# A change to a kernel

A Trainium2 kernel in raw Bass. Each change is traced through the code before it is run; then its result is given, and at the end why.

## The inputs

From the reference program:

~~~python
kernel_name = 'mk_vit_tower_postln_d1_tok_img1024_r4_4dbc27'
~~~

The reference program's inputs, by name, type and shape:

~~~text
x: float32 [8, 3, 256, 256]
L0_tok_scharr: float32 [2, 1, 3, 3]
L0_attn_Wq: float32 [256, 256]
L0_attn_bq: float32 [256]
L0_attn_Wk: float32 [256, 256]
L0_attn_bk: float32 [256]
L0_attn_Wv: float32 [256, 256]
L0_attn_bv: float32 [256]
L0_ffn_Wr: float32 [256, 8]
L0_ffn_W1: float32 [8, 256, 1024]
L0_ffn_W2: float32 [8, 1024, 256]
~~~

## The kernel

This version passes the check below. Parts that the changes do not touch are left out, as marked.

~~~python
from contextlib import ExitStack
import numpy as np
import concourse.bass as bass
from concourse import mybir
P = 128
ALU = mybir.AluOpType
ACT = mybir.ActivationFunctionType
AX_X = mybir.AxisListType.X
F32 = mybir.dt.float32
F32R = mybir.dt.float32r
BF16 = mybir.dt.bfloat16
U32 = mybir.dt.uint32
GRAY = (0.2989, 0.587, 0.114)
EPS = 1e-5
MASKED = -3.0e38
CAP_FACTOR = 1.25
NOWHERE = 1 << 20
def vit_tower_kernel(
    nc: bass.Bass,
    x: bass.AP,
    scharr: bass.AP,
    Wq: bass.AP,
# ... lines 23 to 31 left out
):
    B, CH, S, D = x.shape
    E, _, F = W1.shape
    DC, SC, FC = D // P, S // P, F // P
    T = B * S
    CAP = int(CAP_FACTOR * T / E)
    TAPS = 3
    GR = P // TAPS
    GO = GR - TAPS + 1
    GROUPS = -(-S // GO)
    PAD_ROWS = (GROUPS - 1) * GO + GR
    PAD_COLS = D + TAPS - 1
    ROW = D + 2
    SLOTS = [(i, min(P, CAP - i)) for i in range(0, CAP, P)]
    NS = len(SLOTS)
    LAST_TILES = ((0,), tuple(range(1, NS)))
    SCALE = float(D) ** -0.5
    assert D == 2 * P and S == 2 * P and CH == 3 and F % P == 0
    dispatched = nc.dram_tensor("dispatched", [E * CAP, ROW], F32, kind="Internal").ap()
    padded = nc.dram_tensor("padded", [B, PAD_ROWS, PAD_COLS], F32, kind="Internal").ap()
    out_rows = out.rearrange("b s d -> (b s) d")
    with ExitStack() as ctx:
        def sb(name, shape, dt=F32):
            return ctx.enter_context(nc.sbuf_tensor(name, shape, dt))
        def sem(name):
            return ctx.enter_context(nc.semaphore(name))
        bank = [ctx.enter_context(nc.psum_tensor(f"bank{i}", [P, 512], F32)) for i in range(8)]
        LOGITS, COUNTS, VALUES = 0, SC * E, P
        ident = sb("ident", [P, P])
        causal = sb("causal", [P, S])
        tri = sb("tri", [P, P], BF16)
        ones = sb("ones", [P, P], BF16)
        tap_mask = sb("tap_mask", [P, TAPS, GO])
        TAP_COLS = 2 * TAPS * TAPS - (TAPS - 1)
# ... lines 66 to 79 left out
        wr = sb("wr", [P, DC, E])
        key_bias = sb("key_bias", [P, DC])
        bias_dot = sb("bias_dot", [P, 1])
        WCOLS = DC * F + FC * D
        PIECE = WCOLS // 4
# ... lines 85 to 87 left out
        VCOLS = D + 2
        attn_hi = w_hi[:, 1, :]
        attn_lo = w_lo[:, 1, :]
        def halves(start, *dims):
            n = int(np.prod(dims))
            names = "abc"[:len(dims)]
            cut = f"p ({' '.join(names)}) -> p {' '.join(names)}"
            sizes = dict(zip(names, dims))
            return [t[:, start:start + n].rearrange(cut, **sizes) for t in (attn_hi, attn_lo)]
# ... lines 97 to 101 left out
        PIX, SHIFTED, EIN = 2 * CH * SC * D, 2 * GROUPS * D, E * NS * ROW
# ... lines 103 to 132 left out
        TR = 3
        trow = sb("trow", [P, TR, SC, ROW])
        tT = sb("tT", [P, DC, S])
# ... lines 136 to 140 left out
        onehot = sb("onehot", [P, 2, SC, E], BF16)
        onehots = sb("onehots", [P, B + 1, E], BF16)
# ... lines 143 to 187 left out
        edges_ready = sem("edges_ready")
# ... lines 189 to 199 left out
        rowc_ready = sem("rowc_ready")
# ... lines 201 to 220 left out
        slot_ready = sem("slot_ready")
        factor_ready = sem("factor_ready")
        w_hi_ready = sem("w_hi_ready")
        w_lo_ready = sem("w_lo_ready")
# ... lines 225 to 234 left out
        z_ready = sem("z_ready")
        block = ctx.enter_context(nc.Block())
        dispatched_w = dispatched.rearrange("(k p) r -> p k r", p=P)
        BLANKS = 4
        KB = E * CAP // P // BLANKS
        AHEAD_CONV, AHEAD_GRAY = 2, 4
        SPLIT_AT = 4
        @block.sync
        def _(sp):
            def load_picture(b):
                if b >= 2:
                    sp.wait_ge(gray_ready, b - 1)
                sp.dma_start(pix[:, b % 2].rearrange("p c s d -> p (c s) d"),
                             x[b].rearrange("c (s p) d -> p (c s) d", p=P)).then_inc(pix_in[b % 2], 16)
            def store_gray(b):
                sp.wait_ge(gray_ready, b + 1)
                sp.dma_start(padded[b, 1:1 + S, :].rearrange("(s p) d -> p s d", p=P), gray[:, b % 2]
                             ).then_inc(gray_out[b % 2], 16)
            def load_shifted(b):
                sp.wait_ge(gray_out[b % 2], 16 * (b // 2 + 1))
                if b == 0:
                    sp.wait_ge(frame_out, 32)
                if b >= 2:
                    sp.wait_ge(conv_done, DC * (b - 1))
                for dx in range(TAPS):
                    src = bass.AP(padded.tensor, padded[b, 0, dx].offset,
                                  [[PAD_COLS, GR], [GO * PAD_COLS, GROUPS], [1, D]])
                    sp.dma_start(shifted[dx * GR:(dx + 1) * GR, b % 2], src).then_inc(shifted_in[b % 2], 16)
            def load_first(e):
                if e >= 2:
                    sp.wait_ge(w_lo_ready, 4 * (e - 1))
                sp.dma_start(w_raw[:, e % 2, 0:DC * F].rearrange("p (c f) -> p c f", c=DC),
                             W1[e].rearrange("(c p) f -> p c f", p=P)).then_inc(w_in[e % 2], 16)
            def load_second(e):
                sp.dma_start(w_raw[:, e % 2, DC * F:WCOLS].rearrange("p (c d) -> p c d", c=FC),
                             W2[e].rearrange("(c p) d -> p c d", p=P)).then_inc(w_in[e % 2], 16)
            def store_lone(b):
                sp.wait_ge(lone_ready, b + 1)
                sp.dma_start(out_rows[b * S:(b + 1) * S].rearrange("(s p) d -> p s d", p=P), lone[:, b % 2]
                             ).then_inc(lone_out[b % 2], 16)
            def fill_table(k):
                sp.dma_start(dispatched_w[:, k * KB:(k + 1) * KB, :],
                             blank[:, :].unsqueeze(1).broadcast_to([P, KB, ROW])).then_inc(blanked, 16)
# ... lines 278 to 295 left out
            sp.dma_start(bvb[:, :], bv.rearrange("(o d) -> o d", o=1).broadcast_to([P, D])).then_inc(consts_in, 16)
            sp.dma_start(wr[:, :, :], Wr.rearrange("(c p) e -> p c e", p=P)).then_inc(consts_in, 16)
            sp.wait_ge(pool_const, 2)
            for b in range(1, AHEAD_GRAY):
# ... lines 300 to 333 left out
        def _(pool):
            steps = [0]
            def step(ins):
                steps[0] += 1
                ins.then_inc(pool_step, 1)
            def settle():
                pool.wait_ge(pool_step, steps[0])
            def link(ins):
                step(ins)
                settle()
# ... lines 344 to 372 left out
            def tokens(b):
                pool.wait_ge(edges_ready, DC * (b + 1))
                if b >= 2:
                    pool.wait_ge(scores_done, b - 1)
                pool.tensor_tensor(xT[:, b % 2], edges_abs[:, :, 0, :], edges_abs[:, :, 1, :], ALU.add
                                   ).then_inc(xT_ready, 1)
            def tokens_low(b):
                pool.wait_ge(xT_hi_ready, b + 1)
                pool.tensor_tensor(xT_lo[:, b % 2], xT[:, b % 2], xT_hi[:, b % 2].bitcast(F32), ALU.subtract
                                   ).then_inc(xT_lo_ready, 1)
            def scale_rows(b):
                pool.wait_ge(var_ready, b + 1)
                if b >= 2:
                    pool.wait_ge(t_ready, SC * (b - 1))
                link(pool.tensor_tensor(rstd[:, b % 2], ve[:, :], minus_half[:, 0:SC], ALU.pow))
                pool.tensor_tensor(nmr[:, b % 2], nmean[:, :], rstd[:, b % 2], ALU.mult).then_inc(rstd_ready, 1)
            def number_rows(b):
                if b >= TR:
                    pool.wait_ge(rows_out[b % TR], 16 * SC * (b // TR))
                step(pool.tensor_copy(trow[:, b % TR, :, D + 1:D + 2].bitcast(U32),
                                      token_id[:, SC * b:SC * b + SC].unsqueeze(2)))
            def scale_lone(b):
                link(pool.tensor_tensor(v2[:, :], rstd[:, b % 2], rstd[:, b % 2], ALU.mult))
                link(pool.tensor_tensor(v2n[:, :], v2[:, :], mv[:, :, 1], ALU.mult))
                link(pool.tensor_scalar(v2e[:, :], v2n[:, :], 1.0, EPS / 4, ALU.mult, ALU.add))
                if b >= 2:
                    pool.wait_ge(lone_ready, b - 1)
                pool.tensor_tensor(lone_scale[:, b % 2], v2e[:, :], minus_half[:, 0:SC], ALU.pow
                                   ).then_inc(lone_scale_ready, 1)
            def exp_bias(b):
                pool.wait_ge(nmax_ready, SC * (b + 1))
                pool.wait_ge(rowc_ready, b + 1)
                if b >= 1:
                    pool.wait_ge(probs_ready, b)
                link(pool.tensor_tensor(nfull[:, :], nmax[:, :], rowc[:, :], ALU.subtract))
                pool.tensor_tensor(nbias[:, :], nfull[:, :], rowc[:, :], ALU.add).then_inc(nbias_ready, 1)
            def scatter(b):
                pool.wait_ge(slot_ready, b + 1)
                pool.wait_ge(factor_ready, b + 1)
                settle()
                if b == 0:
                    pool.wait_ge(blanked, 16 * BLANKS)
                for s in range(SC):
                    pool.indirect_dma_start(
                        dispatched, bass.IndirectOffsetOnAxis(ap=slot[:, b % TR, s:s + 1], axis=0),
                        trow[:, b % TR, s, :], None, bounds_check=E * CAP - 1, oob_is_err=False
                    ).then_inc(rows_out[b % TR], 16)
            def split_low(n):
                e, k = divmod(n, 4)
                c = slice(k * PIECE, (k + 1) * PIECE)
                pool.wait_ge(w_hi_ready, n + 1)
                pool.tensor_tensor(w_lo[:, e % 2, c], w_raw[:, e % 2, c], w_hi[:, e % 2, c].bitcast(F32),
                                   ALU.subtract).then_inc(w_lo_ready, 1)
            for i in range(B + 2):
                if 1 <= i <= B:
                    number_rows(i - 1)
                if 2 <= i + 1 < B:
                    tokens_low(i + 1)
                if 1 <= i <= B:
                    scale_rows(i - 1)
                if i < B:
                    exp_bias(i)
                if 1 <= i <= B:
                    scale_lone(i - 1)
                if i >= 2:
                    scatter(i - 2)
                if i == 0:
                    tokens(1)
                    tokens_low(1)
                if i + AHEAD_CONV < B:
                    tokens(i + AHEAD_CONV)
                if 0 <= i - SPLIT_AT < 4:
                    split_low(i - SPLIT_AT)
            def scatter_out(e):
                pool.wait_ge(yvar_ready, e + 1)
                if e >= 2:
                    pool.wait_ge(z_ready, e - 1)
                link(pool.tensor_tensor(yrstd[:, e % 2], yve[:, :], minus_half[:, 0:NS], ALU.pow))
                pool.tensor_tensor(ynmr[:, e % 2], ynmean[:, :], yrstd[:, e % 2], ALU.mult).then_inc(yrstd_ready, 1)
                if e == 0:
                    for i in range(2):
                        pool.wait_ge(lone_out[i], 16 * (B // 2))
                pool.wait_ge(z_ready, e + 1)
                for j, (_, n) in enumerate(SLOTS):
                    pool.indirect_dma_start(
                        out_rows,
                        bass.IndirectOffsetOnAxis(ap=ein[0:n, e, j, D + 1:D + 2].bitcast(U32), axis=0),
                        z[0:n, e % 2, j, :], None, bounds_check=T - 1, oob_is_err=False
                    ).then_inc(z_out[e % 2], 16)
# ... lines 462 to 477 left out
        def _(act):
            def scale_red(b):
                act.wait_ge(pix_in[b % 2], 16 * (b // 2 + 1))
                if b >= 2:
                    act.wait_ge(gray_ready, b - 1)
                act.activation(red[:, b % 2], pix[:, b % 2, 0], ACT.Copy, scale=GRAY[0]).then_inc(red_ready, 1)
            def edges(b):
                if b >= 1:
                    act.wait_ge(xT_ready, b)
                for c in range(DC):
                    act.wait_ge(conv_done, DC * b + c + 1)
                    act.activation(edges_abs[:, c].rearrange("p f s -> p (f s)"), bank[c][:, :], ACT.Abs
                                   ).then_inc(edges_ready, 1)
            def tokens_high(b):
                act.wait_ge(xT_ready, b + 1)
                if b >= 2:
                    act.wait_ge(scores_done, b - 1)
                act.activation(xT_hi[:, b % 2], xT[:, b % 2], ACT.Copy).then_inc(xT_hi_ready, 1)
            def project_keys(b):
                act.wait_ge(y_done, b + 1)
                if b >= 1:
                    act.wait_ge(scores_done, b)
                for c in range(DC):
                    ins = act.activation(yT_hi[:, c, :], bank[3][:, c * S:(c + 1) * S], ACT.Identity,
                                         bias=key_bias[:, c:c + 1])
                ins.then_inc(yT_hi_ready, 1)
            def project_values(b):
                act.wait_ge(v_done, b + 1)
                if b >= 2:
                    act.wait_ge(attn_done, b - 1)
                act.activation(val[:, b % 2, 0, :], bank[3][:, 0:D], ACT.Copy)
                act.activation(val[:, b % 2, 1, :], bank[4][:, VALUES:VALUES + D], ACT.Copy)
            def row_constant(b):
                if b >= 1:
                    act.wait_ge(nbias_ready, b)
                for s, (at, o) in enumerate(((3, D), (4, VALUES + D))):
                    ins = act.activation(rowc[:, s:s + 1], bank[at][:, o:o + 1], ACT.Identity,
                                         bias=bias_dot[:, 0:1], scale=SCALE)
                ins.then_inc(rowc_ready, 1)
            def probs(b):
                act.wait_ge(nbias_ready, b + 1)
                if b >= 1:
                    act.wait_ge(pT_done, b)
                for s in range(SC):
                    n = (s + 1) * P
                    ins = act.activation(prob[:, s, 0:n], score[:, s, 0:n], ACT.Exp, bias=nbias[:, s:s + 1],
                                         scale=-1.0, accum_out=psumr[:, b % 2, s:s + 1])
                ins.then_inc(probs_ready, 1)
            def prob_t(b):
                act.wait_ge(pT_done, b + 1)
                if b >= 1:
                    act.wait_ge(attn_done, b)
                act.activation(probT[:, :], bank[7][:, 0:S + P], ACT.Copy).then_inc(probT_ready, 1)
            def norm_rows(b):
                act.wait_ge(rstd_ready, b + 1)
                if b >= TR:
                    act.wait_ge(rows_out[b % TR], 16 * SC * (b // TR))
                    act.wait_ge(tT_done, b - TR + 1)
                for s in range(SC):
                    act.activation(trow[:, b % TR, s, 0:D], resid[:, b % 2, s, :], ACT.Identity,
                                   bias=nmr[:, b % 2, s:s + 1], scale=rstd[:, b % 2, s:s + 1]).then_inc(t_ready, 1)
            def norm_lone(b):
                act.wait_ge(lone_scale_ready, b + 1)
                act.wait_ge(t_ready, SC * (b + 1))
                if b >= 2:
                    act.wait_ge(lone_out[b % 2], 16 * (b // 2))
                for s in range(SC):
                    ins = act.activation(lone[:, b % 2, s, :], trow[:, b % TR, s, 0:D], ACT.Copy,
                                         scale=lone_scale[:, b % 2, s:s + 1])
                ins.then_inc(lone_ready, 1)
            def t_t(b):
                act.wait_ge(tT_done, b + 1)
                if b >= 1:
                    act.wait_ge(logits_done, b)
                act.activation(tT[:, :, :].rearrange("p c s -> p (c s)"), bank[2][:, :], ACT.Copy
                               ).then_inc(tT_ready, 1)
            def route_exp(b):
                act.wait_ge(lsub_ready, b + 1)
                act.activation(lexp[:, :, :], lsub[:, :, :], ACT.Exp).then_inc(lexp_ready, 1)
            def split_high(n):
                e, k = divmod(n, 4)
                c = slice(k * PIECE, (k + 1) * PIECE)
                act.wait_ge(w_in[e % 2], 32 * (e // 2 + 1))
                if e >= 2:
                    act.wait_ge(h_used, FC * (e - 1))
                act.activation(w_hi[:, e % 2, c], w_raw[:, e % 2, c], ACT.Copy).then_inc(w_hi_ready, 1)
# ... lines 564 to 568 left out
            scale_red(1)
            edges(0)
            tokens_high(0)
            scale_red(2)
            scale_red(3)
            act.wait_ge(setup_ev, 1)
            for i in range(B + 2):
                if 2 <= i:
                    t_t(i - 2)
                if 1 <= i <= B:
                    prob_t(i - 1)
                if i < B:
                    project_keys(i)
                if 2 <= i + 1 < B:
                    tokens_high(i + 1)
                if 2 <= i:
                    norm_lone(i - 2)
                    route_exp(i - 2)
                if 0 <= i - SPLIT_AT < 4:
                    split_high(i - SPLIT_AT)
                if i < B:
                    if i + AHEAD_GRAY < B:
                        scale_red(i + AHEAD_GRAY)
                    project_values(i)
                    row_constant(i)
                if 1 <= i <= B:
                    norm_rows(i - 1)
                if i < B:
                    probs(i)
                if i == 0:
                    edges(1)
                    tokens_high(1)
                if i + AHEAD_CONV < B:
                    edges(i + AHEAD_CONV)
            def ein_t(e):
                act.wait_ge(einT_done, e + 1)
                if e >= 2:
                    act.wait_ge(h_done, FC * (e - 1))
                for c, b in enumerate((3, 7)):
                    act.activation(einT_hi[:, e % 2, c, :], bank[b][:, 0:CAP], ACT.Copy).then_inc(einT_hi_ready, 1)
            def hidden(e, j):
                n = FC * e + j
                act.wait_ge(h_done, n + 1)
                if n >= 3:
                    act.wait_ge(h_used, n - 2)
                act.activation(h_hi[:, n % 3, :], bank[n % 3][:, 0:CAP], ACT.Relu).then_inc(h_hi_ready, 1)
            def norm_out(e):
                act.wait_ge(yrstd_ready, e + 1)
                if e >= 2:
                    act.wait_ge(z_out[e % 2], 16 * NS * (e // 2))
                for j, (_, n) in enumerate(SLOTS):
                    ins = act.activation(z[0:n, e % 2, j, :], y[0:n, e % 2, j, :], ACT.Identity,
                                         bias=ynmr[0:n, e % 2, j:j + 1], scale=yrstd[0:n, e % 2, j:j + 1])
                ins.then_inc(z_ready, 1)
# ... lines 623 to 647 left out
        def _(dve):
            steps = [0]
            def step(ins):
                steps[0] += 1
                ins.then_inc(dve_step, 1)
            def settle():
                dve.wait_ge(dve_step, steps[0])
            def link(ins):
                step(ins)
                settle()
            def make_gray(b):
                dve.wait_ge(red_ready, b + 1)
                if b >= 2:
                    dve.wait_ge(gray_out[b % 2], 16 * (b // 2))
                link(dve.scalar_tensor_tensor(red[:, b % 2], pix[:, b % 2, 1], GRAY[1], red[:, b % 2],
                                              ALU.mult, ALU.add))
                dve.scalar_tensor_tensor(gray[:, b % 2, :, 1:D + 1], pix[:, b % 2, 2], GRAY[2], red[:, b % 2],
                                         ALU.mult, ALU.add).then_inc(gray_ready, 1)
            K = TAPS * GR
# ... lines 667 to 670 left out
            for dy in range(TAPS):
# ... lines 672 to 683 left out
                settle()
            def residual_in(b, s):
                if s == 0:
                    dve.wait_ge(xnat_done, b + 1)
                ins = dve.tensor_tensor(xb[:, b % 2, s, :], bank[2][:, s * D:(s + 1) * D], bvb[:, :], ALU.add)
                step(ins) if s < SC - 1 else ins.then_inc(xb_ready, 1)
            def keys_low(b):
                dve.wait_ge(yT_hi_ready, b + 1)
                for c in range(DC):
                    ins = dve.scalar_tensor_tensor(yT_lo[:, c, :], bank[3][:, c * S:(c + 1) * S],
                                                   key_bias[:, c:c + 1], yT_hi[:, c, :].bitcast(F32),
                                                   ALU.add, ALU.subtract)
                    if c < DC - 1:
                        step(ins)
                ins.then_inc(yT_ready, 1)
            def softmax_max(b):
                dve.wait_ge(scores_done, b + 1)
                if b >= 1:
                    dve.wait_ge(probs_ready, b)
                for s in range(SC):
                    n = (s + 1) * P
                    dve.tensor_tensor_reduce(score[:, s, 0:n], bank[6][:, s * S:s * S + n],
                                             causal[:, S - n:S], -SCALE, -MASKED, ALU.add, ALU.min,
                                             nmax[:, s:s + 1]).then_inc(nmax_ready, 1)
            def softmax_sum(b):
                dve.wait_ge(probs_ready, b + 1)
                step(dve.reciprocal(rinv[:, b % 2, :], psumr[:, b % 2, :]))
            def attend(b):
                dve.wait_ge(attn_done, b + 1)
                settle()
                dve.wait_ge(xb_ready, b + 1)
                if b >= 2:
                    dve.wait_ge(t_ready, SC * (b - 1))
                for s in range(SC):
                    dve.scalar_tensor_tensor(resid[:, b % 2, s, :], bank[5][:, s * D:(s + 1) * D],
                                             rinv[:, b % 2, s:s + 1], xb[:, b % 2, s, :], ALU.mult, ALU.add
                                             ).then_inc(resid_ready, 1)
                for s in range(SC):
                    dve.wait_ge(resid_ready, SC * b + s + 1)
                    step(dve.bn_stats(stats[:, s, :], resid[:, b % 2, s, :]))
                if b >= 1:
                    dve.wait_ge(lone_scale_ready, b)
                settle()
                for s in range(SC):
                    step(dve.bn_aggr(mv[:, s, :], stats[:, s, :]))
                settle()
                step(dve.tensor_scalar(nmean[:, :], mv[:, :, 0], -1.0, None, ALU.mult))
                dve.tensor_scalar(ve[:, :], mv[:, :, 1], EPS, None, ALU.add).then_inc(var_ready, 1)
            def route(b):
                dve.wait_ge(logits_done, b + 1)
                logits = bank[4][:, LOGITS:LOGITS + SC * E].rearrange("p (s e) -> p s e", e=E)
                link(dve.tensor_reduce(lmax[:, :], logits, AX_X, ALU.max))
                peak = lmax[:, :].unsqueeze(2).broadcast_to([P, SC, E])
                step(dve.tensor_tensor(hit[:, :, :], logits, peak, ALU.is_equal))
                dve.tensor_tensor(lsub[:, :, :], logits, peak, ALU.subtract).then_inc(lsub_ready, 1)
                settle()
                link(dve.tensor_tensor(hrank[:, :, :], hit[:, :, :], rank[:, :, :], ALU.mult))
                link(dve.tensor_reduce(best[:, b % 2], hrank[:, :, :], AX_X, ALU.max))
                link(dve.tensor_tensor(onehot[:, b % 2], rank[:, :, :],
                                       best[:, b % 2].unsqueeze(2).broadcast_to([P, SC, E]), ALU.is_equal))
                link(dve.tensor_tensor(onehots[:, b + 1, :], onehots[:, b, :], onehot[:, b % 2, 0, :], ALU.add))
                dve.tensor_tensor(onehots[:, b + 1, :], onehots[:, b + 1, :], onehot[:, b % 2, 1, :], ALU.add
                                  ).then_inc(onehot_ready, 1)
                dve.wait_ge(onehot_ready, b + 1)
            def factor(b):
                dve.wait_ge(lexp_ready, b + 1)
                link(dve.tensor_reduce(lsum[:, :], lexp[:, :, :], AX_X, ALU.add))
                dve.reciprocal(trow[:, b % TR, :, D], lsum[:, :]).then_inc(factor_ready, 1)
            def assign(b):
                dve.wait_ge(count_done, b + 1)
                count = bank[4][:, COUNTS:COUNTS + SC * E].rearrange("p (s e) -> p s e", e=E)
                step(dve.tensor_tensor(mine[:, :, :], onehot[:, b % 2], count, ALU.mult))
                step(dve.tensor_scalar(base[:, :], best[:, b % 2], -float(CAP), float(E * CAP - 1),
                                       ALU.mult, ALU.add))
                settle()
                link(dve.tensor_reduce(place[:, :], mine[:, :, :], AX_X, ALU.add))
                step(dve.tensor_scalar(over[:, :], place[:, :], float(CAP), float(NOWHERE), ALU.is_gt, ALU.mult))
                step(dve.tensor_tensor(basep[:, :], base[:, :], place[:, :], ALU.add))
                settle()
                if b >= TR:
                    dve.wait_ge(rows_out[b % TR], 16 * SC * (b // TR))
                dve.tensor_tensor(slot[:, b % TR, :], basep[:, :], over[:, :], ALU.add).then_inc(slot_ready, 1)
            dve.wait_ge(setup_mm, 2)
            biases = bank[4][:, DC:2 * DC].unsqueeze(2).broadcast_to([P, DC, VCOLS - D])
# ... lines 768 to 782 left out
            make_gray(1)
            dve.wait_ge(edges_ready, DC)
            dve.tensor_tensor(xT[:, 0], edges_abs[:, :, 0, :], edges_abs[:, :, 1, :], ALU.add
                              ).then_inc(xT_ready, 1)
            dve.wait_ge(xT_hi_ready, 1)
            dve.tensor_tensor(xT_lo[:, 0], xT[:, 0], xT_hi[:, 0].bitcast(F32), ALU.subtract
                              ).then_inc(xT_lo_ready, 1)
            make_gray(2)
            make_gray(3)
            dve.wait_ge(pool_const, 4)
            for i in range(B + 2):
                if i < B:
                    keys_low(i)
                if i >= 2 and i != B:
                    route(i - 2)
                if 1 <= i <= B:
                    attend(i - 1)
                if i == B:
                    route(i - 2)
                if i >= 2:
                    factor(i - 2)
                if i < B:
                    residual_in(i, 0)
                    residual_in(i, 1)
                    softmax_max(i)
                if i >= 2:
                    assign(i - 2)
                if i + AHEAD_GRAY < B:
                    make_gray(i + AHEAD_GRAY)
                if i < B:
                    softmax_sum(i)
            def split_low(n):
                e, k = divmod(n, 4)
                c = slice(k * PIECE, (k + 1) * PIECE)
                dve.wait_ge(w_hi_ready, n + 1)
                dve.tensor_tensor(w_lo[:, e % 2, c], w_raw[:, e % 2, c], w_hi[:, e % 2, c].bitcast(F32),
                                  ALU.subtract).then_inc(w_lo_ready, 1)
            def ein_t(e):
                for c, b in enumerate((3, 7)):
                    dve.wait_ge(einT_hi_ready, DC * e + c + 1)
                    ins = dve.tensor_tensor(einT_lo[:, e % 2, c, :], bank[b][:, 0:CAP],
                                            einT_hi[:, e % 2, c, :].bitcast(F32), ALU.subtract)
                ins.then_inc(einT_ready, 1)
            def hidden(e, j):
                n = FC * e + j
                dve.wait_ge(h_hi_ready, n + 1)
                dve.scalar_tensor_tensor(h_lo[:, n % 3, :], bank[n % 3][:, 0:CAP], 0.0,
                                         h_hi[:, n % 3, :].bitcast(F32), ALU.max, ALU.subtract
                                         ).then_inc(h_ready, 1)
            def expert_out(e):
                if e >= 2:
                    dve.wait_ge(z_ready, e - 1)
                for j, (_, n) in enumerate(SLOTS):
                    if j < NS - 1:
                        dve.wait_ge(tile_done, (NS - 1) * e + j + 1)
                    else:
                        dve.wait_ge(h_used, FC * (e + 1))
                    dve.scalar_tensor_tensor(y[0:n, e % 2, j, :], bank[4 + j][0:n, 0:D],
                                             ein[0:n, e, j, D:D + 1], ein[0:n, e, j, 0:D],
                                             ALU.mult, ALU.add).then_inc(y_ready, 1)
            def expert_stats(e):
                for j, (_, n) in enumerate(SLOTS):
                    dve.wait_ge(y_ready, NS * e + j + 1)
                    step(dve.bn_stats(ystats[0:n, j, :], y[0:n, e % 2, j, :]))
            def expert_var(e):
                if e >= 1:
                    dve.wait_ge(yrstd_ready, e)
                settle()
                for j, (_, n) in enumerate(SLOTS):
                    step(dve.bn_aggr(ymv[0:n, j, :], ystats[0:n, j, :]))
                settle()
                step(dve.tensor_scalar(ynmean[:, :], ymv[:, :, 0], -1.0, None, ALU.mult))
                settle()
                dve.tensor_scalar(yve[:, :], ymv[:, :, 1], EPS, None, ALU.add).then_inc(yvar_ready, 1)
            ein_t(0)
            for e in range(E):
                for j in range(FC):
                    hidden(e, j)
                    if e >= 1:
                        if j in (0, 2):
                            split_low(4 * e + 2 + j // 2)
# ... lines 864 to 895 left out
        def _(pe):
            def product(to, a, b, first, last):
                (ah, al), (bh, bl) = a, b
                pe.matmul(to, ah, bh, start=first, stop=False)
                pe.matmul(to, ah, bl, start=False, stop=False)
                return pe.matmul(to, al, bh, start=False, stop=last)
            def setup():
                pe.wait_ge(attn_w_in, 16 * 3)
                pe.wait_ge(pool_const, 3)
                for c in range(DC):
                    for k in range(DC):
                        ins = pe.transpose(bank[2][:, c * D + k * P:c * D + (k + 1) * P],
                                           wv[:, k, c * P:(c + 1) * P], ident[:, :])
                ins.then_inc(setup_mm, 1)
                pe.wait_ge(bias_in, 16 * 2)
                for c in range(DC):
                    for k in range(DC):
                        pe.matmul(bank[3][:, c * D:(c + 1) * D], wq[:, k, c * P:(c + 1) * P], wk[:, k, :],
                                  start=(k == 0), stop=(k == DC - 1))
                for c in range(DC):
                    for k in range(DC):
                        pe.matmul(bank[4][:, c:c + 1], wk[:, k, c * P:(c + 1) * P], bqc[:, k:k + 1],
                                  start=(k == 0), stop=(k == DC - 1))
                for c in range(DC):
                    for k in range(DC):
                        pe.matmul(bank[4][:, DC + c:DC + c + 1], wq[:, k, c * P:(c + 1) * P], bkc[:, k:k + 1],
                                  start=(k == 0), stop=(k == DC - 1))
                for k in range(DC):
                    ins = pe.matmul(bank[4][:, 2 * DC:2 * DC + 1], bqc[:, k:k + 1].broadcast_to([P, P]),
                                    bkc[:, k:k + 1], start=(k == 0), stop=(k == DC - 1))
                ins.then_inc(setup_mm, 1)
            def convolve(b):
                pe.wait_ge(shifted_in[b % 2], 16 * TAPS * (b // 2 + 1))
                K = TAPS * GR
                for c in range(DC):
                    if b >= 1:
                        pe.wait_ge(edges_ready, DC * (b - 1) + c + 1)
                    acc = bank[c][:, :].rearrange("p (f s) -> p f s", f=2)
                    for g in range(GROUPS):
                        n = min(GO, S - g * GO)
                        ins = pe.matmul(acc[:, :, g * GO:g * GO + n], shifted[0:K, b % 2, g, c * P:(c + 1) * P],
                                        band[0:K, :, 0:n], start=True, stop=True)
                    ins.then_inc(conv_done, 1)
            def project_keys(b):
                pe.wait_ge(xT_lo_ready, b + 1)
                if b >= 1:
                    pe.wait_ge(rowc_ready, b)
                for c in range(DC):
                    for k in range(DC):
                        w = slice(c * P, (c + 1) * P)
                        ins = product(bank[3][:, c * S:(c + 1) * S], (wqk_hi[:, k, w], wqk_lo[:, k, w]),
                                      (xT_hi[:, b % 2, k, :], xT_lo[:, b % 2, k, :]), k == 0, k == DC - 1)
                ins.then_inc(y_done, 1)
            def tokens_as_rows(b):
                if b >= 2:
                    pe.wait_ge(tT_ready, b - 1)
                for s in range(SC):
                    for c in range(DC):
                        ins = pe.transpose(bank[2][:, s * D + c * P:s * D + (c + 1) * P],
                                           xT[:, b % 2, c, s * P:(s + 1) * P], ident[:, :])
                ins.then_inc(xnat_done, 1)
            def project_values(b):
                pe.wait_ge(yT_ready, b + 1)
                for s, (at, o) in enumerate(((3, 0), (4, VALUES))):
                    if s == 1 and b >= 2:
                        pe.wait_ge(lsub_ready, b - 1)
                    t = slice(s * P, (s + 1) * P)
                    for k in range(DC):
                        ins = product(bank[at][:, o:o + VCOLS], (xT_hi[:, b % 2, k, t], xT_lo[:, b % 2, k, t]),
                                      (wvT_hi[:, k, :], wvT_lo[:, k, :]), k == 0, k == DC - 1)
                ins.then_inc(v_done, 1)
            def scores(b):
                if b >= 1:
                    pe.wait_ge(nmax_ready, SC * b)
                for s in range(SC):
                    n = (s + 1) * P
                    for k in range(DC):
                        q = slice(s * P, (s + 1) * P)
                        ins = product(bank[6][:, s * S:s * S + n], (yT_hi[:, k, q], yT_lo[:, k, q]),
                                      (xT_hi[:, b % 2, k, 0:n], xT_lo[:, b % 2, k, 0:n]), k == 0, k == DC - 1)
                ins.then_inc(scores_done, 1)
            def prob_t(b):
                pe.wait_ge(probs_ready, b + 1)
                pe.transpose(bank[7][:, 0:P], prob[:, 0, 0:P], ident[:, :])
                pe.transpose(bank[7][:, P:2 * P], prob[:, 1, 0:P], ident[:, :])
                pe.transpose(bank[7][:, 2 * P:3 * P], prob[:, 1, P:2 * P], ident[:, :]).then_inc(pT_done, 1)
            def attend(b):
                pe.wait_ge(probT_ready, b + 1)
                if b >= 1:
                    pe.wait_ge(resid_ready, SC * b)
                pe.matmul(bank[5][:, 0:D], probT[:, 0:P], val[:, b % 2, 0, :], start=True, stop=True)
                pe.matmul(bank[5][:, D:2 * D], probT[:, P:2 * P], val[:, b % 2, 0, :], start=True, stop=False)
                pe.matmul(bank[5][:, D:2 * D], probT[:, 2 * P:3 * P], val[:, b % 2, 1, :], start=False, stop=True
                          ).then_inc(attn_done, 1)
            def turn(b):
                pe.wait_ge(t_ready, SC * (b + 1))
                pe.wait_ge(xb_ready, min(b + 2, B))
                for c in range(DC):
                    for s in range(SC):
                        ins = pe.transpose(bank[2][:, c * S + s * P:c * S + (s + 1) * P],
                                           trow[:, b % TR, s, c * P:(c + 1) * P], ident[:, :])
                ins.then_inc(tT_done, 1)
            def logits(b):
                pe.wait_ge(tT_ready, b + 1)
                if b >= 1:
                    pe.wait_ge(slot_ready, b)
                    pe.wait_ge(rowc_ready, min(b + 2, B))
                for s in range(SC):
                    for k in range(DC):
                        o = LOGITS + s * E
                        ins = pe.matmul(bank[4][:, o:o + E], tT[:, k, s * P:(s + 1) * P], wr[:, k, :],
                                        start=(k == 0), stop=(k == DC - 1))
                ins.then_inc(logits_done, 1)
            def count(b):
                pe.wait_ge(onehot_ready, b + 1)
                pe.wait_ge(rowc_ready, min(b + 3, B))
                o = COUNTS
                pe.matmul(bank[4][:, o:o + E], ones[:, :], onehots[:, b, :], start=True, stop=False)
                pe.matmul(bank[4][:, o:o + E], tri[:, :], onehot[:, b % 2, 0, :], start=False, stop=True)
                pe.matmul(bank[4][:, o + E:o + 2 * E], ones[:, :], onehots[:, b, :], start=True, stop=False)
                pe.matmul(bank[4][:, o + E:o + 2 * E], ones[:, :], onehot[:, b % 2, 0, :], start=False, stop=False)
                pe.matmul(bank[4][:, o + E:o + 2 * E], tri[:, :], onehot[:, b % 2, 1, :], start=False, stop=True
                          ).then_inc(count_done, 1)
            setup()
            pe.wait_ge(band_ready, 2)
            convolve(0)
            pe.wait_ge(setup_ev, 1)
            for i in range(B + 2):
                if 1 <= i <= B:
                    prob_t(i - 1)
                if i < B:
                    project_keys(i)
                    tokens_as_rows(i)
                if 2 <= i and i != B:
                    logits(i - 2)
                if 1 <= i <= B:
                    attend(i - 1)
                if i == B:
                    logits(i - 2)
                if i < B:
                    project_values(i)
                    scores(i)
                if i >= 2:
                    count(i - 2)
                if i == 0:
                    convolve(1)
                if i + AHEAD_CONV < B:
                    convolve(i + AHEAD_CONV)
                if 1 <= i <= B:
                    turn(i - 1)
            def ein_t(e):
                pe.wait_ge(ein_in[e], 32)
                if e >= 1:
                    pe.wait_ge(einT_ready, e)
                for c, b in enumerate((3, 7)):
                    for j, (o, n) in enumerate(SLOTS):
                        ins = pe.transpose(bank[b][:, o:o + n], ein[0:n, e, j, c * P:(c + 1) * P],
                                           ident[0:n, 0:n])
                ins.then_inc(einT_done, 1)
            def hidden(e, j):
                n = FC * e + j
                if j == 0:
                    pe.wait_ge(einT_ready, e + 1)
                    pe.wait_ge(w_lo_ready, 4 * e + 2)
                if n >= 3:
                    pe.wait_ge(h_ready, n - 2)
                for k in range(DC):
                    w = slice(k * F + j * P, k * F + (j + 1) * P)
                    ins = product(bank[n % 3][:, 0:CAP], (w_hi[:, e % 2, w], w_lo[:, e % 2, w]),
                                  (einT_hi[:, e % 2, k, :], einT_lo[:, e % 2, k, :]), k == 0, k == DC - 1)
                ins.then_inc(h_done, 1)
            def expert_out(e, j):
                n = FC * e + j
                pe.wait_ge(h_ready, n + 1)
                if j % 4 == 0:
                    pe.wait_ge(w_lo_ready, 4 * e + 3 + j // 4)
                w = slice(DC * F + j * D, DC * F + (j + 1) * D)
                for i, (o, m) in enumerate(SLOTS):
# ... lines 1074 to 1098 left out
_INS = ['x', 'L0_tok_scharr', 'L0_attn_Wq', 'L0_attn_bq', 'L0_attn_Wk', 'L0_attn_bk', 'L0_attn_Wv', 'L0_attn_bv',
        'L0_ffn_Wr', 'L0_ffn_W1', 'L0_ffn_W2']
_OUTS = [((8, 256, 256), 'float32')]
def kernel(**inputs):
# ... lines 1103 to 1108 left out
    for name in _INS:
        a = _np.ascontiguousarray(inputs[name])
        arrays[f"in_{name}_dram"] = a
        args.append(nc.dram_tensor(f"in_{name}_dram", a.shape, _mybir.dt.from_np(a.dtype), kind="ExternalInput").ap())
    for i, (shape, dtype) in enumerate(_OUTS):
        dt = _mybir.dt.from_np(_np.dtype(dtype))
        args.append(nc.dram_tensor(f"out_{i}_dram", shape, dt, kind="ExternalOutput").ap())
# ... lines 1116 to 1120 left out
~~~

## The check

Each version is built for the chip and then run in the instruction-level simulator with its race detector on. The run must end, and the outputs must be finite and agree with the reference within bounds. A version can fail by a data race, a semaphore race, a deadlock, NaN or inf, wrong values, a read of memory that it has not written, or a refusal by the build. The simulator fills memory that was never written with NaN and refuses most reads of bytes that still belong to an earlier tile. The race detector takes semaphore waits and drains, with what follows from them, as order. Queue order serves between TensorE's matmuls and transposes, except in the row-tile case below; on another engine it does not order a compute instruction's write after an earlier compute instruction's read, whatever the distance. It also counts as data races, when nothing orders them, two engines on one PSUM bank and 32-partition quadrant, reads included; two matmuls from different row tiles of one tiling mode into one bank and quadrant; and two Pool instructions in which different Q7 cores both read or both write the same 16 partitions, the cores being counted from each operand's start partition. A wait on an engine's compute instruction covers its earlier compute instructions. Most reads of SBUF or PSUM bytes last written under another tensor's name are refused, padding included.

## Change 1, to the kernel above

~~~diff
--- before.py
+++ after.py
@@ -238,7 +238,10 @@
         BLANKS = 4
         KB = E * CAP // P // BLANKS
         AHEAD_CONV, AHEAD_GRAY = 2, 4
-        SPLIT_AT = 4
+        L = B - 1
+        SPLIT_AT, SPLIT_EARLY = 4, 2
+        def route_bank(b):
+            return bank[4] if b < L - 1 else bank[b - (L - 1)]
         @block.sync
         def _(sp):
             def load_picture(b):
@@ -423,16 +426,13 @@
                 pool.wait_ge(w_hi_ready, n + 1)
                 pool.tensor_tensor(w_lo[:, e % 2, c], w_raw[:, e % 2, c], w_hi[:, e % 2, c].bitcast(F32),
                                    ALU.subtract).then_inc(w_lo_ready, 1)
-            for i in range(B + 2):
-                if 1 <= i <= B:
+            for i in range(L):
+                if i >= 1:
                     number_rows(i - 1)
-                if 2 <= i + 1 < B:
                     tokens_low(i + 1)
-                if 1 <= i <= B:
                     scale_rows(i - 1)
-                if i < B:
-                    exp_bias(i)
-                if 1 <= i <= B:
+                exp_bias(i)
+                if i >= 1:
                     scale_lone(i - 1)
                 if i >= 2:
                     scatter(i - 2)
@@ -441,8 +441,18 @@
                     tokens_low(1)
                 if i + AHEAD_CONV < B:
                     tokens(i + AHEAD_CONV)
-                if 0 <= i - SPLIT_AT < 4:
+                if 0 <= i - SPLIT_AT < SPLIT_EARLY:
                     split_low(i - SPLIT_AT)
+            number_rows(L - 1)
+            exp_bias(L)
+            scale_rows(L - 1)
+            scale_lone(L - 1)
+            number_rows(L)
+            scale_rows(L)
+            scatter(L - 2)
+            scale_lone(L)
+            scatter(L - 1)
+            scatter(L)
             def scatter_out(e):
                 pool.wait_ge(yvar_ready, e + 1)
                 if e >= 2:
@@ -572,34 +582,50 @@
             scale_red(2)
             scale_red(3)
             act.wait_ge(setup_ev, 1)
-            for i in range(B + 2):
-                if 2 <= i:
+            for i in range(L):
+                if i >= 2:
                     t_t(i - 2)
-                if 1 <= i <= B:
+                if i >= 1:
                     prob_t(i - 1)
-                if i < B:
-                    project_keys(i)
-                if 2 <= i + 1 < B:
+                project_keys(i)
+                if i >= 1:
                     tokens_high(i + 1)
-                if 2 <= i:
+                if i >= 2:
                     norm_lone(i - 2)
                     route_exp(i - 2)
-                if 0 <= i - SPLIT_AT < 4:
+                if 0 <= i - SPLIT_AT < SPLIT_EARLY:
                     split_high(i - SPLIT_AT)
-                if i < B:
-                    if i + AHEAD_GRAY < B:
-                        scale_red(i + AHEAD_GRAY)
-                    project_values(i)
-                    row_constant(i)
-                if 1 <= i <= B:
+                if i + AHEAD_GRAY < B:
+                    scale_red(i + AHEAD_GRAY)
+                project_values(i)
+                row_constant(i)
+                if i >= 1:
                     norm_rows(i - 1)
-                if i < B:
-                    probs(i)
+                probs(i)
                 if i == 0:
                     edges(1)
                     tokens_high(1)
                 if i + AHEAD_CONV < B:
                     edges(i + AHEAD_CONV)
+            t_t(L - 2)
+            prob_t(L - 1)
+            project_keys(L)
+            project_values(L)
+            row_constant(L)
+            probs(L)
+            prob_t(L)
+            route_exp(L - 2)
+            norm_lone(L - 2)
+            norm_rows(L - 1)
+            t_t(L - 1)
+            norm_rows(L)
+            route_exp(L - 1)
+            t_t(L)
+            norm_lone(L - 1)
+            route_exp(L)
+            norm_lone(L)
+            for n in range(SPLIT_EARLY, 4):
+                split_high(n)
             def ein_t(e):
                 act.wait_ge(einT_done, e + 1)
                 if e >= 2:
@@ -731,7 +757,7 @@
                 dve.tensor_scalar(ve[:, :], mv[:, :, 1], EPS, None, ALU.add).then_inc(var_ready, 1)
             def route(b):
                 dve.wait_ge(logits_done, b + 1)
-                logits = bank[4][:, LOGITS:LOGITS + SC * E].rearrange("p (s e) -> p s e", e=E)
+                logits = route_bank(b)[:, LOGITS:LOGITS + SC * E].rearrange("p (s e) -> p s e", e=E)
                 link(dve.tensor_reduce(lmax[:, :], logits, AX_X, ALU.max))
                 peak = lmax[:, :].unsqueeze(2).broadcast_to([P, SC, E])
                 step(dve.tensor_tensor(hit[:, :, :], logits, peak, ALU.is_equal))
@@ -751,7 +777,7 @@
                 dve.reciprocal(trow[:, b % TR, :, D], lsum[:, :]).then_inc(factor_ready, 1)
             def assign(b):
                 dve.wait_ge(count_done, b + 1)
-                count = bank[4][:, COUNTS:COUNTS + SC * E].rearrange("p (s e) -> p s e", e=E)
+                count = route_bank(b)[:, COUNTS:COUNTS + SC * E].rearrange("p (s e) -> p s e", e=E)
                 step(dve.tensor_tensor(mine[:, :, :], onehot[:, b % 2], count, ALU.mult))
                 step(dve.tensor_scalar(base[:, :], best[:, b % 2], -float(CAP), float(E * CAP - 1),
                                        ALU.mult, ALU.add))
@@ -790,27 +816,38 @@
             make_gray(2)
             make_gray(3)
             dve.wait_ge(pool_const, 4)
-            for i in range(B + 2):
-                if i < B:
-                    keys_low(i)
-                if i >= 2 and i != B:
+            for i in range(L):
+                keys_low(i)
+                if i >= 2:
                     route(i - 2)
-                if 1 <= i <= B:
+                if i >= 1:
                     attend(i - 1)
-                if i == B:
-                    route(i - 2)
                 if i >= 2:
                     factor(i - 2)
-                if i < B:
-                    residual_in(i, 0)
-                    residual_in(i, 1)
-                    softmax_max(i)
+                residual_in(i, 0)
+                residual_in(i, 1)
+                softmax_max(i)
                 if i >= 2:
                     assign(i - 2)
                 if i + AHEAD_GRAY < B:
                     make_gray(i + AHEAD_GRAY)
-                if i < B:
-                    softmax_sum(i)
+                softmax_sum(i)
+            keys_low(L)
+            residual_in(L, 0)
+            residual_in(L, 1)
+            softmax_max(L)
+            attend(L - 1)
+            route(L - 2)
+            factor(L - 2)
+            softmax_sum(L)
+            attend(L)
+            assign(L - 2)
+            route(L - 1)
+            factor(L - 1)
+            assign(L - 1)
+            route(L)
+            factor(L)
+            assign(L)
             def split_low(n):
                 e, k = divmod(n, 4)
                 c = slice(k * PIECE, (k + 1) * PIECE)
@@ -854,6 +891,9 @@
                 step(dve.tensor_scalar(ynmean[:, :], ymv[:, :, 0], -1.0, None, ALU.mult))
                 settle()
                 dve.tensor_scalar(yve[:, :], ymv[:, :, 1], EPS, None, ALU.add).then_inc(yvar_ready, 1)
+            dve.wait_ge(w_lo_ready, SPLIT_EARLY)
+            for n in range(SPLIT_EARLY, 4):
+                split_low(n)
             ein_t(0)
             for e in range(E):
                 for j in range(FC):
@@ -997,52 +1037,71 @@
                 ins.then_inc(tT_done, 1)
             def logits(b):
                 pe.wait_ge(tT_ready, b + 1)
-                if b >= 1:
-                    pe.wait_ge(slot_ready, b)
-                    pe.wait_ge(rowc_ready, min(b + 2, B))
+                if b >= L - 1:
+                    pe.wait_ge(edges_ready, DC * B)
+                else:
+                    if b >= 1:
+                        pe.wait_ge(slot_ready, b)
+                    pe.wait_ge(rowc_ready, b + 2 if b < L - 2 else B)
                 for s in range(SC):
                     for k in range(DC):
                         o = LOGITS + s * E
-                        ins = pe.matmul(bank[4][:, o:o + E], tT[:, k, s * P:(s + 1) * P], wr[:, k, :],
+                        ins = pe.matmul(route_bank(b)[:, o:o + E], tT[:, k, s * P:(s + 1) * P], wr[:, k, :],
                                         start=(k == 0), stop=(k == DC - 1))
                 ins.then_inc(logits_done, 1)
             def count(b):
                 pe.wait_ge(onehot_ready, b + 1)
-                pe.wait_ge(rowc_ready, min(b + 3, B))
-                o = COUNTS
-                pe.matmul(bank[4][:, o:o + E], ones[:, :], onehots[:, b, :], start=True, stop=False)
-                pe.matmul(bank[4][:, o:o + E], tri[:, :], onehot[:, b % 2, 0, :], start=False, stop=True)
-                pe.matmul(bank[4][:, o + E:o + 2 * E], ones[:, :], onehots[:, b, :], start=True, stop=False)
-                pe.matmul(bank[4][:, o + E:o + 2 * E], ones[:, :], onehot[:, b % 2, 0, :], start=False, stop=False)
-                pe.matmul(bank[4][:, o + E:o + 2 * E], tri[:, :], onehot[:, b % 2, 1, :], start=False, stop=True
+                if b < L - 1:
+                    pe.wait_ge(rowc_ready, min(b + 3, B))
+                o, acc = COUNTS, route_bank(b)
+                pe.matmul(acc[:, o:o + E], ones[:, :], onehots[:, b, :], start=True, stop=False)
+                pe.matmul(acc[:, o:o + E], tri[:, :], onehot[:, b % 2, 0, :], start=False, stop=True)
+                pe.matmul(acc[:, o + E:o + 2 * E], ones[:, :], onehots[:, b, :], start=True, stop=False)
+                pe.matmul(acc[:, o + E:o + 2 * E], ones[:, :], onehot[:, b % 2, 0, :], start=False, stop=False)
+                pe.matmul(acc[:, o + E:o + 2 * E], tri[:, :], onehot[:, b % 2, 1, :], start=False, stop=True
                           ).then_inc(count_done, 1)
             setup()
             pe.wait_ge(band_ready, 2)
             convolve(0)
             pe.wait_ge(setup_ev, 1)
-            for i in range(B + 2):
-                if 1 <= i <= B:
+            project_keys(0)
+            for i in range(L):
+                if i >= 1:
                     prob_t(i - 1)
-                if i < B:
+                if 1 <= i:
                     project_keys(i)
-                    tokens_as_rows(i)
-                if 2 <= i and i != B:
+                tokens_as_rows(i)
+                if i >= 2:
                     logits(i - 2)
-                if 1 <= i <= B:
+                if i >= 1:
                     attend(i - 1)
-                if i == B:
-                    logits(i - 2)
-                if i < B:
-                    project_values(i)
-                    scores(i)
+                project_values(i)
+                scores(i)
                 if i >= 2:
                     count(i - 2)
                 if i == 0:
                     convolve(1)
                 if i + AHEAD_CONV < B:
                     convolve(i + AHEAD_CONV)
-                if 1 <= i <= B:
+                if i == L - 1:
+                    project_keys(L)
+                if i >= 1:
                     turn(i - 1)
+            prob_t(L - 1)
+            tokens_as_rows(L)
+            project_values(L)
+            scores(L)
+            attend(L - 1)
+            logits(L - 2)
+            prob_t(L)
+            attend(L)
+            count(L - 2)
+            turn(L - 1)
+            logits(L - 1)
+            turn(L)
+            count(L - 1)
+            logits(L)
+            count(L)
             def ein_t(e):
                 pe.wait_ge(ein_in[e], 32)
                 if e >= 1:
~~~

### Trace

1. The diff, hunk by hunk.
- Constants: adds `L = B - 1`, `SPLIT_EARLY = 2`, and `route_bank(b)`, which picks bank 4, 0 or 1.
- Pool: the loop becomes `range(L)` with an unrolled tail. Touches `trow`, `rstd`, `nbias`, `slot`, `w_lo`.
- ScalarE: same cut, new tail order, `split_high(2..3)` at the end. Touches banks 2, 3, 4, 7.
- `route`/`assign`: their PSUM reads move to `route_bank(b)`.
- VectorE: same cut, new tail; `split_low(2..3)` moves here behind `dve.wait_ge(w_lo_ready, SPLIT_EARLY)`.
- TensorE: `logits` and `count` get new banks and waits; `project_keys(0)` is hoisted, `project_keys(L)` goes to the end of trip 6, new tail. `project_values`, `scores`, `attend` and `turn` keep their text.

2. Numbers. `_OUTS` gives B = 8, so L = 7. S = D = 256 from the output shape, so DC = SC = 2. `route_bank(b)` is bank 4 for b = 0..5, bank 0 for b = 6, bank 1 for b = 7. The loops run i = 0..6. `i + AHEAD_CONV < B` holds to i = 5, so `convolve(7)` and `edges(7)` both fall in trip 5.

3. Are banks 0 and 1 free for routing? Their last user is `convolve(7)`, read by `edges(7)`. `logits(6)` and `logits(7)` wait `edges_ready >= DC * B` = 16, met only after both copies of `edges(7)`. Later `hidden(0, 0)` writes bank 0, waiting `einT_ready >= 1`, an increment of VectorE's `ein_t(0)`, issued after `assign(7)`. A wait on a compute instruction covers its engine's earlier compute instructions, so the late readers are ordered too. `count(6)` reads no bank; it follows `onehot_ready >= 7`, after `route(6)` has read bank 0.

4. First trips. i = 0 on TensorE: `project_keys(0)`, `tokens_as_rows(0)`, `project_values(0)`, `scores(0)`, `convolve(1)`. Same order as before, since `project_keys(0)` merely sits outside. For i = 1 the wait `rowc_ready >= 1` is met by ScalarE's `row_constant(0)` in trip 0.

5. A middle trip, i = 3. TensorE: `prob_t(2)`, `project_keys(3)`, `tokens_as_rows(3)`, `logits(1)`, `attend(2)`, `project_values(3)`, `scores(3)`, `count(1)`. `project_values(3)` at s = 1 waits `lsub_ready >= 2`. `route(1)` supplies the second increment and needs `logits_done >= 2`, from `logits(1)`, issued earlier in the same trip. So `project_values(b)` depends on `logits(b-2)` standing ahead of it on TensorE.

6. Last trip, i = 6. TensorE: `prob_t(5)`, `project_keys(6)`, `tokens_as_rows(6)`, `logits(4)`, `attend(5)`, `project_values(6)`, `scores(6)`, `count(4)`, `project_keys(7)`, `turn(5)`. `project_values(6)` waits `lsub_ready >= 5`, which is `route(4)`, fed by `logits(4)`: met. `logits(4)` waits `rowc_ready >= 6`, from ScalarE trip 5: met. `count(4)` waits 7, from `row_constant(6)`, which needs only `v_done >= 7`: met.

7. Does the early `project_keys(7)` race on bank 3? It waits `rowc_ready >= 7`, which covers ScalarE's `project_values(6)` and `row_constant(6)` reads. `keys_low(6)` read bank 3 before its `yT_ready`, awaited by `project_values(6)`. Its input needs `xT_lo_ready >= 8`: Pool trip 6 runs `tokens_low(7)` after ScalarE's `tokens_high(7)`, which needs `scores_done >= 6` and `xT_ready >= 8`, both available. No conflict there.

8. Start of the tails. TensorE `prob_t(6)` needs `probs_ready >= 7`, from ScalarE's trip 6. `tokens_as_rows(7)` waits `tT_ready >= 6`: ScalarE's `t_t(5)` heads its tail, after `tT_done >= 6` from `turn(5)` and `logits_done >= 5`. That passes. ScalarE's `project_keys(7)` needs `y_done >= 8` and `scores_done >= 7`: both present. VectorE's `keys_low(7)` then raises `yT_ready` to 8, and TensorE enters `project_values(7)`.

9. `project_values(7)`, s = 0 writes bank 3. At s = 1 the line is `if s == 1 and b >= 2: pe.wait_ge(lsub_ready, b - 1)`, so it requires `lsub_ready >= 6`. The printed increment is in `route(b)`, one per call. VectorE's loop `if i >= 2: route(i - 2)` makes calls 0..4, five increments. The sixth is `route(5)`, which opens with `dve.wait_ge(logits_done, 6)`.

10. Who raises `logits_done` to 6? `logits(0..4)` in trips 2..6 give five. The sixth is `logits(L - 2)` = `logits(5)`. The tail reads `prob_t(L - 1)`, `tokens_as_rows(L)`, `project_values(L)`, `scores(L)`, `attend(L - 1)`, `logits(L - 2)`. It stands behind `project_values(7)` on TensorE's own stream. TensorE waits on VectorE's `route(5)`, and that waits on a TensorE instruction the blocked sequencer has not reached. The old loop had `logits(5)` ahead of `project_values(7)` in trip 7.

11. Could VectorE get round it? Its tail stands at `residual_in(7)`, then `softmax_max(7)`, waiting `scores_done >= 8`; `scores(7)` is behind the same TensorE wait. So VectorE does not even reach `route(5)`. ScalarE's `project_values(7)` waits `v_done >= 8`, never raised. Pool's `exp_bias(7)` waits on `nmax_ready >= 16`. All four stop.

12. The other new wait on `logits(5)`, `rowc_ready >= 8`, would add a second dependence on `project_values(7)`: `row_constant(7)` needs `v_done >= 8`. Both orders are therefore tied together, and the two conditions contradict each other.

13. Remaining places. VectorE's `wait_ge(w_lo_ready, 2)` orders its increments after Pool's two, so the shared semaphore keeps one order. ScalarE's `split_high(2)` needs only the weight load. Some lines (768 to 782, 864 to 895) are left out; the old exact pairing of `route` and `project_values` counts agrees with `route` as the source of `lsub_ready`.

14. Weighing. No race was found on the path up to the tail, and banks 0 and 1 are guarded. The cycle `project_values(7)` → `route(5)` → `logits(5)` → `project_values(7)` depends on no timing and is met on every schedule, before any output of the experts. The forecast is a run that stops with the engines waiting on each other.

Verdict before the run: it deadlocks (chance of passing: 2 in 100).

### Result

The version deadlocked.

~~~text
DeadlockException: Deadlock detected!
simulate(): machine quiescent with 40 timeline(s) still parked — deadlock:
  core 0 I-154: parked on SemWait { wait: SyncWait { sync_type: semaphore, id: 163, ant_name: Some("lone_ready"), wait_mode: sem_ge_imm, wait_value: Some(6), wait_reg: None }, receive_overhead_ns: 0 }
  core 0 I-1732: parked on SemWait { wait: SyncWait { sync_type: semaphore, id: 151, ant_name: Some("scores_done"), wait_mode: sem_ge_imm, wait_value: Some(8), wait_reg: None }, receive_overhead_ns: 11 }
  core 0 I-2926: parked on SemWait { wait: SyncWait { sync_type: semaphore, id: 167, ant_name: Some("lsub_ready"), wait_mode: sem_ge_imm, wait_value: Some(6), wait_reg: None }, receive_overhead_ns: 29 }
~~~

## Trying a fix

Steps 9 to 11 hold: `lsub_ready` 6 is `project_values(7)`, `scores_done` 8 is `softmax_max(7)`, and `lone_ready` 6 is `store_lone(5)`; only three of 40 timelines are printed. The repair caps the count at `route(4)`, the last bank-4 routing ahead, keeping the new order.

~~~diff
--- before.py
+++ after.py
@@ -999,5 +999,5 @@
                 for s, (at, o) in enumerate(((3, 0), (4, VALUES))):
                     if s == 1 and b >= 2:
-                        pe.wait_ge(lsub_ready, b - 1)
+                        pe.wait_ge(lsub_ready, min(b - 1, L - 2))
                     t = slice(s * P, (s + 1) * P)
                     for k in range(DC):
~~~

For b = 7 the wait asks for 5, which `route(4)` supplies. `yT_ready >= 8` comes from `keys_low(7)`, behind `assign(4)` on VectorE, so bank 4's count reads are ordered too. `logits(5)` then finds `slot_ready` 5 and `rowc_ready` 8. The rest of the tail, followed through `count(7)`, shows no further cycle. The risk is a race the stop hid, or a left-out line; a pass is likely. Chance of passing: 88 in 100.

The patched version passed the check.

The pass confirms that capping the wait removes the stop and that the check finds no second fault; the patched version was not run on a chip. It cures the fault, gives up no part of the new order, and adds no order, because `yT_ready >= 8` already covers `route(4)`. Naming `store_lone(5)` is an inference: its call is left out, and the other printed wait for `lone_ready` 6, in `scale_lone(7)`, stands behind `exp_bias(7)`, where Pool stops.

## Why change 1 failed

The deciding rule comes from the code: a wait must not need an increment that depends on a later instruction of the waiting stream. Before the change, trip 7 issued `logits(5)` ahead of `project_values(7)`, so `route(5)` could run first. With the calls swapped, the routing reads of bank 4 that `project_values(7)` must follow end with `assign(4)`. The new VectorE tail closes a second cycle, the one that the printed waits show: `route(5)` stands behind `softmax_max(7)`, which needs `scores(7)`, and that stands behind `project_values(7)` on TensorE. Putting `logits(5)` back ahead would therefore not have been enough. The cycle is in the program itself, so a chip would hang as well.

The trace in hindsight. Steps 9 and 10 decided it, and the run bears out the account of VectorE in step 11.

The TensorE lists of steps 4 and 5 are incomplete: trip 0 also issues `convolve(2)`, and trip 3 also issues `convolve(5)` and `turn(2)`. Their conclusions do not turn on these calls.

Step 6 is false in "needs only `v_done >= 7`": `row_constant(6)` also waits `nbias_ready` >= 6, and ScalarE's `project_values(6)` ahead of it waits `attn_done` >= 5. Both are met, so its conclusion stands.

Step 12's `rowc_ready >= 8` stays in the patched version. It is met there because `project_values(7)` no longer waits on `logits(5)`, so that second dependence is no fault of its own. Step 13 rested partly on left-out lines; the message settles that `lsub_ready` does not reach 6.

To carry over. When calls are reordered, as where a software-pipelined loop's last trips are unrolled, recount every wait in the moved calls, and every wait on their increments, against the increments available at that point, following each producer back to see whether it depends on an instruction now later in the waiting engine's stream.
